# A change to a kernel

A Trainium2 kernel in raw Bass. Each change is traced through the code before it is run; then its result is given, and at the end why.

## The inputs

From the reference program:

~~~python
kernel_name = 'mk_gnn_ffn_d4_gnn_r32_4947c1'
~~~

The reference program's inputs, by name, type and shape:

~~~text
x: float32 [3125, 256]
src: int32 [50000]
dst: int32 [50000]
edge_weight: float32 [50000]
node_vec: float32 [3125]
L0_gnn_W: float32 [256, 256]
L0_ffn_gate_w: float32 [256, 8]
L0_ffn_gate_b: float32 [8]
L0_ffn_w1: float32 [8, 256, 1024]
L0_ffn_b1: float32 [8, 1024]
L0_ffn_w2: float32 [8, 1024, 256]
L0_ffn_b2: float32 [8, 256]
L1_gnn_W: float32 [3, 256, 256]
L1_gnn_b: float32 [3, 256]
L1_ffn_Wr: float32 [256, 8]
L1_ffn_W1s: float32 [256, 1024]
L1_ffn_b1s: float32 [1024]
L1_ffn_W2s: float32 [1024, 256]
L1_ffn_b2s: float32 [256]
L1_ffn_W1p: float32 [8, 256, 1024]
L1_ffn_b1p: float32 [8, 1024]
L1_ffn_W2p: float32 [8, 1024, 256]
L1_ffn_b2p: float32 [8, 256]
L2_gnn_W: float32 [256, 256]
L2_gnn_b: float32 [256]
L2_gnn_gamma: float32 [256]
L2_gnn_beta: float32 [256]
L2_ffn_router_w1: float32 [256, 128]
L2_ffn_router_b1: float32 [128]
L2_ffn_router_w2: float32 [128, 6]
L2_ffn_router_b2: float32 [6]
L2_ffn_expert_w1: float32 [6, 256, 256]
L2_ffn_expert_b1: float32 [6, 256]
L2_ffn_expert_w2: float32 [6, 256, 256]
L2_ffn_expert_b2: float32 [6, 256]
L2_ffn_expert_w3: float32 [6, 256, 256]
L2_ffn_expert_b3: float32 [6, 256]
L3_gnn_gat_w: float32 [256, 256]
L3_gnn_gat_a_src: float32 [4, 64]
L3_gnn_gat_a_tgt: float32 [4, 64]
L3_gnn_gat_b: float32 [256]
L3_gnn_ln_local_g: float32 [256]
L3_gnn_ln_local_b: float32 [256]
L3_gnn_ln_global_g: float32 [256]
L3_gnn_ln_global_b: float32 [256]
L3_gnn_ln2_g: float32 [256]
L3_gnn_ln2_b: float32 [256]
L3_gnn_in_proj_w: float32 [512, 256]
L3_gnn_conv_w: float32 [256, 4]
L3_gnn_conv_b: float32 [256]
L3_gnn_x_proj_w: float32 [48, 256]
L3_gnn_dt_proj_w: float32 [256, 16]
L3_gnn_dt_proj_b: float32 [256]
L3_gnn_A_log: float32 [256, 16]
L3_gnn_D_param: float32 [256]
L3_gnn_out_proj_w: float32 [256, 256]
L3_gnn_wl: float32 [256, 256]
L3_gnn_wg: float32 [256, 256]
L3_gnn_ff1_w: float32 [512, 256]
L3_gnn_ff1_b: float32 [512]
L3_gnn_ff2_w: float32 [256, 512]
L3_gnn_ff2_b: float32 [256]
L3_ffn_W1: float32 [256, 1024]
L3_ffn_b1: float32 [1024]
L3_ffn_Wg: float32 [1024, 8]
L3_ffn_bg: float32 [8]
L3_ffn_Wd: float32 [8, 1024, 256]
L3_ffn_bd: float32 [8, 256]
~~~

## The kernel

This version passes the check below. Parts that the changes do not touch are left out, as marked.

~~~python
from contextlib import ExitStack
import concourse.bass as bass
from concourse import mybir
ALU = mybir.AluOpType
ACT = mybir.ActivationFunctionType
F32 = mybir.dt.float32
BF16 = mybir.dt.bfloat16
I32 = mybir.dt.int32
U32 = mybir.dt.uint32
U16 = mybir.dt.uint16
F16 = mybir.dt.float16
F32R = mybir.dt.float32r
AX_X = mybir.AxisListType.X
RMAX = bass.bass_isa.ReduceOp.max
P = 128
N_NODES = 3125
D = 256
KD = D // P
NT = (N_NODES + P - 1) // P
NP = NT * P
LAST = N_NODES - (NT - 1) * P
G = 5
NG = NT // G
# ... lines 24 to 26 left out
RING = 16
HALF = RING // 2
ST = (SLOT_TILES + RING - 1) // RING * RING
SP_ = ST + RING
# ... lines 31 to 34 left out
HEADS, STATES, TAPS, RANK = 4, 16, 4, 16
CH = 400
NCH = NP // CH
TC = 640
NTC = NP // TC
STEP = RING // 2
STEPS = ST // STEP
ROW = D + HEADS
DEAD = NP - 1
PARTS = 3
ds, ts = bass.ds, bass.ts
# ... lines 46 to 61 left out
    def sb(self, name, shape, dt=F32):
        return self.ctx.enter_context(self.nc.sbuf_tensor(f"{self.name}_{name}", shape, dt))
# ... lines 64 to 71 left out
class RowDma:
    values = {}
    def __init__(self, nc, j, each):
        self.sem = nc.row_dma[j]
        self.start = self.values.get(j, 0)
        self.values[j] = self.start + each
    def wait(self, eng, count):
        eng.wait_ge(self.sem, self.start + count)
class Chain:
    def __init__(self, eng, sem):
        self.eng, self.sem, self.n = eng, sem, 0
    def __call__(self, ins):
        self.n += 1
        ins.then_inc(self.sem, 1)
# ... lines 86 to 90 left out
COLUMNS = 4
SCATTERED = 240
def load_constants(nc, k, edges):
    with Phase(nc, "init") as ph:
# ... lines 95 to 97 left out
        with nc.Block() as b:
# ... lines 99 to 105 left out
            def _(v):
# ... lines 107 to 116 left out
                v.tensor_scalar(k.lastmask[:, :], k.pnum[:, :], float(LAST), None, ALU.is_lt).then_inc(dv, 1)
# ... lines 118 to 139 left out
class SecondList:
    def __init__(self, nc, k, lists, rec):
        self.nc, self.k, self.lists, self.rec, self.issued = nc, k, lists, rec, 0
    def begin(self, ph, columns):
        first = self.issued
        self.columns = range(first, first + columns)
        self.counts = [sum(c // HALF % 2 == h for c in range(columns)) for h in range(2)]
        self.placed = [RowDma(self.nc, RING + h, 16 * self.counts[h]) for h in range(2)]
        self.onward = ph.sem("sl_onward")
        self.issued += columns
        self.sent = 0
# ... lines 151 to 157 stand in the diff
        g.memset(empty[:, :, 1].bitcast(F32), -1.0).then_inc(cleared, 1)
        g.wait_ge(cleared, 2)
        g.dma_start(self.rec.rearrange("(p t) w -> p (t w)", p=P), empty[:, :, :].rearrange("p t w -> p (t w)")).then_inc(self.filled.sem, 16)
        self.filled.wait(g, 16)
    def scatter(self, g, columns):
        k = self.k
        for n in range(self.sent, self.sent + columns):
            h, c = n // HALF % 2, self.columns[n]
            if n % HALF == 0 and n >= RING:
                self.placed[h].wait(g, 16 * HALF * (n // RING))
# ... lines 168 to 170 left out
    def finish(self, g):
        for placed, n in zip(self.placed, self.counts):
            placed.wait(g, 16 * n)
    def collect(self, g, ph):
        gi, kl, _, _ = self.lists
        got, back = ph.sb("sl_got", [P, ST, 2], I32), RowDma(self.nc, 3, 16)
# ... lines 177 to 180 left out
def sort_edges(nc, k, x, keys, wt, ns, by_src, by_dst, rec, vrow_dram, table, eps=1e-5):
    with Phase(nc, "es") as ph:
        xld, filled, back, vst = ph.sems("xld", 2, "hardware"), ph.sem("filled", "hardware"), ph.sem("back", "hardware"), ph.sem("vst", "hardware")
        stored = ph.sems("stored", G, "hardware")
        columns = [sum(c // HALF % 2 == h for c in range(SCATTERED)) for h in range(2)]
        placed, passed = [RowDma(nc, RING + h, 16 * columns[h]) for h in range(2)], ph.sem("passed")
        prepared, copied, dve, slots, split_keys = (ph.sem(n) for n in ("prepared", "copied", "dve", "slots", "split"))
        hot, ranked, counts, offsets, weighed, summed, marked, owned = (ph.sems(n, 2) for n in ("hot", "ranked", "counts", "offsets", "weighed", "summed", "marked", "owned"))
        oh_ready, used, hi_ready, lo_ready, away, drawn, moved_on = (ph.sem(n) for n in ("oh", "used", "hi", "lo", "away", "drawn", "onward"))
        valued, vturned, measured, rooted, root, rowed = (ph.sem(n) for n in ("valued", "vturned", "stats", "rooted", "root", "rowed"))
        C = EC - SCATTERED
# ... lines 192 to 216 left out
        with nc.Block() as b:
            @b.sync
            def _(sp):
                sp.dma_start(k.x[0:LAST, NT - 1, :], x[(NT - 1) * P:N_NODES, :]).then_inc(xld[1], 16)
                sp.wait_ge(prepared, 3)
                sp.dma_start(rec.rearrange("(p t) w -> p (t w)", p=P), empty[:, :, :].rearrange("p t w -> p (t w)")).then_inc(filled, 16)
                sp.dma_start(k.x[:, 0:NT - 1, :], x[0:(NT - 1) * P, :].rearrange("(t p) d -> p t d", p=P)).then_inc(xld[0], 16)
                for t in range(NT):
                    sp.wait_ge(rowed, t + 1)
                    sp.dma_start(table[ts(t, P), :], stage[:, t % G, :]).then_inc(stored[t % G], 16)
# ... lines 227 to 236 left out
            def _(g):
# ... lines 238 to 247 left out
                g.wait_ge(filled, 16)
                g.wait_ge(slots, 1)
                for c in range(SCATTERED):
                    if c % HALF == 0 and c >= RING:
                        placed[c // HALF % 2].wait(g, 16 * HALF * (c // RING))
# ... lines 253 to 255 left out
            def _(v):
# ... lines 257 to 264 left out
                def rank_step(q, j):
                    if j < NT:
                        v.tensor_scalar(oh[:, j, :], hi[:, q, :], k.iota[0:EP, j:j + 1], None, ALU.is_equal).then_inc(hot[q], 1)
# ... lines 268 to 270 left out
                def count(q):
# ... lines 272 to 274 left out
                    v.sem_inc(counts[q], 1)
# ... lines 276 to 301 left out
                def high_hots(n):
# ... lines 303 to 305 left out
                    v.tensor_tensor(ohhi[:, ts(n % HIGH, CHUNK), :], k.iota[0:EP, 0:NT].unsqueeze(1).broadcast_to([EP, CHUNK, NT]),
                                    spread(hi[:, n * CHUNK // EC, cols], NT), ALU.is_equal).then_inc(hi_ready, 1)
                def column(i):
                    at, col = i % COLUMNS, SCATTERED + i
# ... lines 310 to 313 left out
                    v.tensor_scalar(ohw[:, at, :], k.iota[0:EP, 0:P], lane[:, col:col + 1], wt[:, col:col + 1], ALU.is_equal, ALU.mult).then_inc(oh_ready, 1)
# ... lines 315 to 327 left out
                v.sem_inc(slots, 1)
# ... lines 329 to 342 left out
                for i in range(2, C):
# ... lines 344 to 384 left out
                    elif NORM0 < i <= NORM0 + NT:
# ... lines 386 to 388 left out
                        v.tensor_scalar(stage[:, t % G, :], k.x[:, t, :], mean[:, t:t + 1], rstd[:, t:t + 1], ALU.subtract, ALU.mult).then_inc(rowed, 1)
# ... lines 390 to 444 left out
            def _(pe):
                def offset(q):
                    pe.wait_ge(counts[q], 1)
# ... lines 448 to 454 left out
                def own(q):
# ... lines 456 to 465 left out
                def column(i):
# ... lines 467 to 486 left out
class NodeRanks:
# ... lines 488 to 494 left out
    def prepare(self, v):
        k = self.k
        v.memset(self.upto[:, 0:1], 0.0)
        v.tensor_tensor(self.earlier[:, :], k.ones[:, :], k.before[:, :], ALU.subtract).then_inc(self.ready, 1)
        v.wait_ge(self.ready, 1)
        v.tensor_tensor(self.earlier[:, :], self.earlier[:, :], k.ident[:, :], ALU.subtract).then_inc(self.ready, 1)
# ... lines 501 to 518 left out
def normalise(nc, name, k, scale=None, table=None, keep=False, dest=None, eps=1e-5, spill=None):
    with Phase(nc, name) as ph:
# ... lines 521 to 527 left out
        with nc.Block() as b:
            @b.vector
            def _(v):
# ... lines 531 to 547 left out
                with v.Fori(0, NG) as i:
                    for j in range(G):
# ... lines 550 to 554 left out
                        if dest is not None or table is not None:
                            v.tensor_scalar(stage[:, j, :], k.x[:, ds(t, 1), :].rearrange("p a d -> p (a d)"), mean[:, ds(t, 1)], rstd[:, ds(t, 1)],
                                            ALU.subtract, ALU.mult).then_inc(ready, 1)
# ... lines 558 to 561 left out
            def _(a):
                a.wait_ge(dve, NT + 7)
                a.activation(rstd[:, :], var[:, :], ACT.Sqrt).then_inc(root, 1)
                if dest is not None:
                    with a.Fori(0, NG) as i:
                        for j in range(G):
                            a.wait_ge(tdone[j], i + 1)
                            a.copy(dest[:, :, ds((i * G + j) * P, P)], pt[:, j, 0:D].rearrange("p (k n) -> p k n", k=KD)).then_inc(evac[j], 1)
# ... lines 570 to 593 left out
def load_tiles(eng, registers, own, first):
    eng.load(registers, own[0:1, ds(first, len(registers))])
    return [eng.snap(r, min_val=0, max_val=NT - 1) for r in registers]
class Tally:
    ROWS = 3
    GROUPS = 2 * (ST // RING) * ROWS
    WIDE = 4 * P
    BANKS = (NP + WIDE - 1) // WIDE
    BLANK = ST
    RING = 3
    EXACT = 4096
    MOST = 16
    SPARE = 64
    SHOWN = SPARE + MOST
# ... lines 608 to 614 stand in the diff
    MOST, SPARE, SHOWN = Tally.MOST, Tally.SPARE, Tally.SHOWN
    iters = ST // RING
    PAIRS = tuple((j, j + 1) for j in range(0, HALF, 2))
    TURN = ROWS * BANKS
    STEPS_BEFORE = tuple(TURN * (c + 1) // len(PAIRS) for c in range(len(PAIRS)))
    AHEAD = ((1, (0, 1, 2)),), ((2, (0, 1)),), ((2, (2,)), (3, (0,))), ((3, (1, 2)),)
    LAG = 2
    with Phase(nc, "at") as ph:
        staged, landed, passed = ph.sem("staged"), ph.row_dmas(RING, 16 * iters), ph.sem("passed")
        oh_ready, summed, added = ph.sem("oh"), ph.sem("summed"), ph.sem("added")
        chain, drawn, cleared, hot, counted, taken, numbered, stepped = (ph.sem(n) for n in ("chain", "drawn", "cleared", "hot", "counted", "taken", "numbered", "stepped"))
        stored, zeroed, crowded, ranked = ph.sems("stored", R, "hardware"), ph.sem("zeroed", "hardware"), ph.sem("crowded"), ph.sem("ranked")
        ix, near_by = ph.sb("ix", [P, RING], U32), ph.sb("near_by", [P, 2, RING])
        rows, oh = ph.sb("rows", [P, RING, D]), ph.sb("oh", [P, RING, P])
        heavy, order, lanes = ph.sb("heavy", [P, NT]), ph.sb("order", [P, NT]), ph.sb("lanes", [P, 1])
        which, prod, found = ph.sb("which", [P, NT, MOST]), ph.sb("prod", [P, NT, MOST]), ph.sb("found", [P, 3, SHOWN])
        ids, diag, base = ph.sb("ids", [P, 3, NT]), ph.sb("diag", [NT, NT]), ph.sb("base", [P, 2])
        number, near = ph.sb("number", [P, LEFT], I32), ph.sb("near", [P, LEFT], F16)
        part = ph.sb("part", [P, SP_], I32)
        right, left, none = (ph.sb(n, [P, SP_]) for n in ("right", "left", "none"))
        place, begun, slot = (ph.sb(n, [NT, SLOTS]) for n in ("place", "begun", "slot"))
        groups_i, groups, first, end, shift, final = (ph.sb(n, [NT, 1], I32 if n == "groups_i" else F32) for n in ("groups_i", "groups", "first", "end", "shift", "final"))
        column = ph.sb("column", [1, SLOTS], I32)
        ohr, ohl = ph.sb("ohr", [P, ROWS, ROWS, WIDE], BF16), ph.sb("ohl", [P, ROWS, ROWS, LEFT], BF16)
        new = k.y_raw[:, 0:ROWS * NP // 2].bitcast(U16).rearrange("p (u n) -> p u n", u=ROWS)
        snap = ph.sb("snap", [P, R, NP], U16)
        pc = ph.ps("pc", [P, BANKS + 1, 512])
        pm, sums = pc[:, BANKS, 0:P], (pc[:, BANKS, 0:D], pc[:, BANKS, D:2 * D])
        begin, spans = k.span[:, 0:1], k.span[:, 1:2]
        with nc.Block() as b:
            @b.gpsimd
            def _(g):
                g.iota(number[:, :], pattern=[[1, LEFT]], base=0, channel_multiplier=0).then_inc(numbered, 1)
                with g.Fori(0, iters) as i:
                    for j in range(RING):
                        if j % HALF == 0:
                            g.wait_ge(staged, 6 * i + 3 * (j // HALF) + 3)
                            g.sem_inc(passed, 1)
                        g.indirect_dma_start(rows[:, j, :], None, table,
                                             bass.IndirectOffsetOnAxis(ap=ix[:, j:j + 1], axis=0)).then_inc(landed[j].sem, 16)
                        if j % HALF == HALF - 1:
# ... lines 656 to 661 stand in the diff
                sp.dma_start(counts[GROUPS * P:(GROUPS + 1) * P, :], snap[:, R - 1, :]).then_inc(zeroed, 16)
                with sp.Fori(0, GROUPS // R) as i:
                    for u in range(R):
                        n = i * R + u
                        sp.wait_ge(stepped, n + ROWS + 1)
                        sp.sem_inc(passed, 1)
                        sp.dma_start(counts[ds(n * P, P), :], snap[:, u, :]).then_inc(stored[u], 16)
                for u in range(R):
                    sp.wait_ge(stored[u], 16 * (GROUPS // R))
            @b.vector
            def _(v):
                c = Chain(v, chain)
                v.tensor_copy(ix[:, :], gi[:, 0:RING]).then_inc(staged, 1)
                v.tensor_copy(near_by[:, 0, :], kl[:, 0:RING]).then_inc(staged, 1)
                v.tensor_copy(near_by[:, 1, :], wl[:, 0:RING]).then_inc(staged, 4)
                v.memset(snap[:, R - 1, :], 0).then_inc(stepped, ROWS)
                c(v.tensor_scalar(groups[:, :], spans, float(ROWS - 1), 683.0, ALU.add, ALU.mult))
# ... lines 679 to 715 left out
                v.memset(acc[:, :, :].rearrange("p k n -> p (k n)"), 0.0).then_inc(added, LAG)
# ... lines 717 to 721 left out
                def hots(n, u, columns, which_rows):
                    v.wait_ge(counted, BANKS * n + BANKS)
                    for j in which_rows:
                        v.tensor_scalar(ohr[:, u, j, :], near[:, 0:WIDE], right[:, ds(columns[j], 1)], None, ALU.is_equal).then_inc(hot, 1)
                        v.tensor_scalar(ohl[:, u, j, :], near[:, :], left[:, ds(columns[j], 1)], None, ALU.is_equal).then_inc(hot, 1)
                def add(i, h, pair):
                    first = i * RING + h * HALF + pair[0]
                    for j, tile in zip(pair, load_tiles(v, tile_numbers, own, first)):
                        v.wait_ge(summed, first + len(pair))
                        v.wait_ge(added, i * RING + h * HALF + j + LAG)
                        v.tensor_tensor(acc[:, :, ts(tile, P)], acc[:, :, ts(tile, P)],
                                        sums[j % 2].rearrange("p (k n) -> p k n", k=KD), ALU.add).then_inc(added, 1)
                def step(r, u, again=True):
                    m = r * ROWS + u
                    v.wait_ge(taken, BANKS * m + 2 * BANKS)
# ... lines 737 to 741 left out
                    v.tensor_tensor(snap[:, u, :], snap[:, (u - 1) % R, :], new[:, u, :], ALU.add).then_inc(stepped, 1)
                def half(i, h, start=0, end=False):
# ... lines 744 to 757 left out
                    now, later = slice(h * HALF, (h + 1) * HALF), ds(i * RING + RING + h * HALF, HALF)
                    v.tensor_copy(ix[:, now], gi[:, later]).then_inc(staged, 1)
                    v.tensor_copy(near_by[:, 0, now], kl[:, later]).then_inc(staged, 1)
                    v.tensor_copy(near_by[:, 1, now], wl[:, later]).then_inc(staged, 1)
# ... lines 762 to 795 left out
            def _(a):
                a.sem_inc(taken, BANKS)
                with a.Fori(0, GROUPS // ROWS) as i:
                    for u in range(ROWS):
# ... lines 800 to 802 left out
                        for q in range(BANKS):
                            w = Tally.width(q)
                            a.wait_ge(counted, BANKS * n + ROWS * BANKS + q + 1)
                            a.copy(new[:, u, q * WIDE:q * WIDE + w], pc[:, q, 0:w]).then_inc(taken, 1)
            @b.tensor
            def _(pe):
                pe.sem_inc(counted, ROWS * BANKS)
# ... lines 810 to 817 left out
                def count(n, u, q):
                    w = Tally.width(q)
                    pe.wait_ge(taken, BANKS * n + q + 1)
# ... lines 821 to 825 left out
                def add_up(i, h, pair):
                    for j in pair:
# ... lines 828 to 830 left out
                        pe.wait_ge(added, i * RING + h * HALF + pair[0] + LAG)
# ... lines 832 to 834 left out
                with pe.Fori(0, iters) as i:
                    for h in range(2):
                        step = 0
                        for c, pair in enumerate(PAIRS):
                            while step < STEPS_BEFORE[c]:
                                s, q = divmod(step, BANKS)
# ... lines 841 to 843 left out
                pe.wait_ge(crowded, 2)
                pe.matmul(pm[:, 16:16 + NT], k.ones[0:NT, :], diag[:, :], start=True, stop=True).then_inc(ranked, 1)
                pe.wait_ge(crowded, 3)
                for q in range(3):
# ... lines 848 to 859 stand in the diff
        met, kept, spread_out = RowDma(nc, 0, 16 * LAYERS), RowDma(nc, 1, 16 * NT * (LAYERS - 1)), RowDma(nc, 2, 48 if first else 16)
        xld = None if first else ph.sems("xld", len(parts), "hardware")
        diffed, looped, multiplied, summed, taken, transformed, freed, scaled, passed = (
            ph.sem(n) for n in ("diffed", "looped", "multiplied", "summed", "taken", "transformed", "freed", "scaled", "passed"))
        upper, halved, chain = (ph.sem(n) for n in ("upper", "halved", "chain"))
        cu, diff, tmp = ph.sb("cu", [P, R, W], U16), ph.sb("diff", [P, DIFFS, W], F32R), ph.sb("tmp", [P, 2, D])
        high, low = ph.sb("high", [P, NT, D], F32R), ph.sb("low", [P, NT, D], F32R)
        if not first:
            corr = ph.sb("corr", [SHOWN, NP], F16)
# ... lines 869 to 882 stand in the diff
                    yield n, s, n * NT + s
        with nc.Block() as b:
            @b.sync
# ... lines 886 to 899 stand in the diff
                    g.indirect_dma_start(k.y[0:SHOWN, NT - 1, :], None, table, bass.IndirectOffsetOnAxis(ap=k.heavy[:, 0:1], axis=0)).then_inc(met.sem, 16)
# ... lines 901 to 909 stand in the diff
                    g.dma_start(corr[SPARE:SHOWN, :], excess).then_inc(spread_out.sem, 16)
                    for n in range(1, len(parts) + 1):
                        g.wait_ge(xld[n - 1], 16)
                    g.indirect_dma_start(k.y[0:SHOWN, NT - 1, :], None, table, bass.IndirectOffsetOnAxis(ap=k.heavy[:, 0:1], axis=0)).then_inc(met.sem, 16)
                    second.scatter(g, columns[0])
                for l in range(1, LAYERS):
# ... lines 916 to 919 left out
                    g.indirect_dma_start(k.y[0:SHOWN, NT - 1, :], None, table, bass.IndirectOffsetOnAxis(ap=k.heavy[:, 0:1], axis=0)).then_inc(met.sem, 16)
                    second.scatter(g, columns[l])
                second.finish(g)
                if not first:
                    second.collect(g, ph)
            @b.scalar
            def _(a):
# ... lines 927 to 929 left out
                for i, l in enumerate(turned):
                    _, w, bias = layers[l]
                    a.dma_start(wsb[:, i, :, :], w.rearrange("(k p) n -> p k n", p=P)).then_inc(wld, 16)
                    a.dma_start(bb[:, i, :], bias.partition_broadcast(P)).then_inc(wld, 16)
                def split(l, s):
# ... lines 935 to 941 stand in the diff
                    a.copy(high[:, s, :], k.y[:, s, :]).then_inc(upper, 1)
# ... lines 943 to 963 stand in the diff
                v.sem_inc(diffed, R)
                def output(i, l, t):
                    w = turned.index(l)
                    v.wait_ge(transformed, i + 1)
# ... lines 968 to 973 left out
                    v.scalar_tensor_tensor(tmp[:, i % 2, :], rows, k.dinv[:, t:t + 1], bb[:, w, :], ALU.mult, ALU.add).then_inc(freed, 1)
                    v.wait_ge(freed, i + 1)
                    v.tensor_scalar(k.y[:, t, :], tmp[:, i % 2, :], 0.0, k.dinv[:, t:t + 1], ALU.max, ALU.mult).then_inc(scaled, 1)
                def halve(l, s):
# ... lines 978 to 984 stand in the diff
                        v.tensor_copy(column[:, :], column_i[:, :]).then_inc(chain, 1)
# ... lines 986 to 1044 stand in the diff
            @b.tensor
            def _(pe):
                def transform(n, j):
                    for i, l, t in outputs(n)[j:j + 1]:
                        pe.wait_ge(taken, BANKS * (n + 1))
                        if i == 0:
                            pe.wait_ge(wld, 32 * len(turned))
                        if i >= 4:
                            pe.wait_ge(freed, i - 3)
                        for q in range(KD):
# ... lines 1055 to 1065 stand in the diff
                        moving = diff[rows, m % DIFFS, ts(q % 2, H)]
                        pe.matmul(pa[:, q, 0:H], high[rows, s, ts(q // 2, P)], moving, start=s == 0, stop=False)
                        mm = pe.matmul(pa[:, q, 0:H], low[rows, s, ts(q // 2, P)], moving, start=False, stop=s == NT - 1)
# ... lines 1069 to 1077 stand in the diff
    return ap.unsqueeze(2).broadcast_to([ap.shape[0], ap.shape[1], n])
HOT = 8
def block_count(pairs, experts, size=BLOCK):
    n = (pairs + experts * (size - 1)) // size
    return n + n % 2
def logits(nc, name, k, hidden, w, bias, E, lg, act=None, w_in=None, b_in=None):
    C = NP // NG
    H = C // 2
    FT = hidden // P
    MB = min(4, 2 * FT)
    with Phase(nc, name) as ph:
# ... lines 1089 to 1100 left out
        with nc.Block() as b:
# ... lines 1102 to 1135 left out
            def _(a):
                a.sem_inc(mid_act, MB)
                a.wait_ge(ld, 16 * n_ld)
                with a.Fori(0, NG) as i:
                    if w_in is not None:
                        for h in range(2):
                            for f in range(FT):
                                a.wait_ge(mid, (2 * i + h) * FT + f + 1)
                                a.activation(hs[:, h, f, :], pm[:, (h * FT + f) % MB, 0:H], act, bias=bin_[:, f:f + 1]).then_inc(mid_act, 1)
                    a.wait_ge(mul, i + 1)
                    dst = lst[:, :].rearrange("e (h n) -> e h n", h=2)
                    if bias is not None:
                        a.activation(dst, pl[0:E, :, 0:H], ACT.Identity, bias=bsb[:, 0:1]).then_inc(evac, 1)
                    else:
                        a.copy(dst, pl[0:E, :, 0:H]).then_inc(evac, 1)
# ... lines 1151 to 1169 left out
class SharedExpert:
    HALF = G * P // 2
# ... lines 1172 to 1177 left out
        self.ph, self.py = ph.ps("sh_ph", [P, 2, 512]), ph.ps("sh_py", [P, 2, 512])
# ... lines 1179 to 1228 left out
def route(nc, name, k, lg, E, kind, nblocks, share=None, size=BLOCK, values=None, second=None, columns=0):
    C = {"capacity": 1, "top1": 1, "shared": 2, "soft2": 2}[kind]
# ... lines 1231 to 1239 left out
        before, tot, incl = (ph.sb(n, [P, N, EE]) for n in ("before", "tot", "incl"))
# ... lines 1241 to 1393 left out
def expert_blocks(nc, name, k, table, ybuf, nblocks, hidden, last, size=BLOCK, rank=False):
# ... lines 1395 to 1402 left out
    own = hidden[0][0].shape[0] > 1
    n_ld = 2 + 2 * (len(per) - own)
    common = [q for q, (w, _, _) in enumerate(hidden) if w.shape[0] == 1]
    with Phase(nc, name) as ph:
# ... lines 1407 to 1420 left out
        pt, phid, py = ph.ps("pt", [P, 2, 512]), ph.ps("phid", [P, NB, 512]), ph.ps("py", [P, 2, 512])
        ranks = NodeRanks(ph, k) if rank else None
        iters = nblocks // 2
        with nc.Block() as b:
# ... lines 1425 to 1442 left out
            def _(pe):
# ... lines 1444 to 1453 left out
                def block(i, s, more):
# ... lines 1455 to 1490 left out
            def _(a):
# ... lines 1492 to 1497 left out
                def block(i, s, more):
# ... lines 1499 to 1518 left out
            def _(v):
                v.sem_inc(ydone, 2)
                def outputs(i, s):
                    stored[s].wait(v, 16 * i)
                    v.wait_ge(loaded[s], 16 * n_ld * i + 16 * n_ld)
                    for n in range(NR):
                        v.wait_ge(ymul, (i * 2 + s) * NR + n + 1)
                        v.tensor_tensor(ys[:, s, n, :], py[:, (s * NR + n) % 2, 0:D], bls[:, s, :], ALU.add).then_inc(ydone, 1)
# ... lines 1527 to 1559 left out
    def __init__(self, acc, w, bias=None):
        self.acc, self.w, self.bias = acc, w, bias
# ... lines 1562 to 1598 left out
class Gathered:
    RING = 16
# ... lines 1601 to 1606 left out
        self.rows = ph.sb("rows", [P, self.RING, self.choices, D])
# ... lines 1608 to 1627 left out
def refresh(nc, name, k, source, scale=None, table=None, keep=False, dest=None, gate=None, spill=None, eps=1e-5):
    TB, SLOTS = 3, 2 * G
    with Phase(nc, name) as ph:
# ... lines 1631 to 1654 left out
        with nc.Block() as b:
# ... lines 1656 to 1726 left out
            def _(a):
# ... lines 1728 to 1731 left out
                def turned(g):
# ... lines 1733 to 1792 left out
def batch_norm(nc, k, gamma, beta, eps=1e-5):
    with Phase(nc, "bn") as ph:
# ... lines 1795 to 1799 left out
        with nc.Block() as b:
# ... lines 1801 to 1825 left out
            def _(v):
# ... lines 1827 to 1841 left out
                with v.Fori(0, NG) as i:
                    at = n + i * G * 3
# ... lines 1844 to 1862 left out
def affine_norm(nc, name, k, src, gain, bias, dest, eps=1e-5):
    with Phase(nc, name) as ph:
# ... lines 1865 to 1868 left out
        with nc.Block() as b:
# ... lines 1870 to 1874 left out
            def _(v):
# ... lines 1876 to 1892 left out
                with v.Fori(0, NG) as i:
                    rows = [dest[:, ds(i * G + j, 1), :].rearrange("p a d -> p (a d)") for j in range(G)]
                    at = n + i * G * m
# ... lines 1896 to 1939 left out
def join_paths(nc, k, w, lists, zs, kept, ys, refill, t2):
    F, own, ZR, RG, SLOTS = D // HEADS, lists[3], 3, 10, 4
    groups = [slice(g * G, g * G + G) for g in range(NG)]
    pairs = [range(t, min(t + 2, NT)) for t in range(0, NT, 2)]
    rows, held = k.rows, k.x
    with Phase(nc, "jp") as ph:
        zld, yld, stored = ph.sems("zld", ZR, "hardware"), ph.sems("yld", NG, "hardware"), ph.sems("stored", G, "hardware")
        wld, vld, refilled = ph.sem("wld", "hardware"), ph.sem("vld", "hardware"), ph.sem("refilled", "hardware")
        begun, risen, powered, told, chain, scaled = (ph.sem(n) for n in ("begun", "risen", "powered", "told", "chain", "scaled"))
# ... lines 1949 to 1960 left out
        with nc.Block() as b:
            @b.sync
            def _(sp):
# ... lines 1964 to 1970 left out
                ends = [max(c - ZR + 1, 0) * CH // P for c in range(NCH)]
# ... lines 1972 to 2221 left out
class GraphAttention:
# ... lines 2223 to 2225 left out
        self.k, self.table, self.kl_rows, self.ag = k, table, kl_rows, ag
        self.gi, self.kl, _, self.own = lists
        self.landed = ph.row_dmas(2, 16 * STEP * (STEPS // 2))
        self.near = ph.sems("at_near", 2, "hardware")
        self.picked, self.hot, self.turned_hot, self.looked, self.joined, self.topped = (ph.sem("at_" + n) for n in ("picked", "hot", "turned_hot", "looked", "joined", "topped"))
        self.turned, self.risen, self.told, self.held, self.powered, self.fallen = (ph.sem("at_" + n) for n in ("turned", "risen", "told", "held", "powered", "fallen"))
        self.weighed, self.summed, self.added, self.chain, self.passed, self.asked, self.went = (ph.sem("at_" + n) for n in ("weighed", "summed", "added", "chain", "passed", "asked", "went"))
        self.ix = ph.sb("at_ix", [P, 2, STEP], U32)
        self.rows, self.oh = ph.sb("at_rows", [P, RING, ROW]), ph.sb("at_oh", [P, RING, P])
# ... lines 2235 to 2238 left out
        self.pa, self.gl, self.pm = ph.ps("at_pa", [P, 2, 512]), ph.ps("at_gl", [P, 2, 256]), ph.ps("at_pm", [P, 512])
# ... lines 2240 to 2267 left out
    def scores(self, v, d, h):
        s = 2 * d + h
        n = self.prepared + s * self.CHAINED
        slots = self.rows[:, h * STEP:(h + 1) * STEP, D:ROW]
# ... lines 2272 to 2291 left out
    def add(self, v, d, h, tiles, which=range(STEP)):
# ... lines 2293 to 2341 left out
    def products(self, pe, d, h, which=range(STEP)):
# ... lines 2343 to 2358 left out
    def weigh(self, a, d, h, which=range(STEP)):
        a.wait_ge(self.powered, 2 * d + h + 3)
        F = D // HEADS
        for j in (h * STEP + n for n in which):
            for q in range(HEADS):
                part = self.rows[:, j, q * F:(q + 1) * F]
                ins = a.activation(part, part, ACT.Identity, scale=self.rows[:, j, D + q:D + q + 1])
            ins.then_inc(self.weighed, 1)
def project_heads(nc, k, w, heads, lists, table, xs, kl_rows):
    W = D + 2 * HEADS
    kl = lists[1]
    with Phase(nc, "tg") as ph:
        ld, mul, ready, done, passed = ph.sem("ld", "hardware"), ph.sem("mul"), ph.sem("ready"), ph.sem("done"), ph.sem("passed")
        stored, spilled, dve, turned, cast = ph.sems("stored", G, "hardware"), ph.sem("spilled", "hardware"), ph.sem("dve"), ph.sem("turned"), ph.sem("cast")
# ... lines 2373 to 2438 left out
def mamba_and_attention(nc, k, w, lists, kl_rows, drams):
    xs, zs, bc, table, y_kept = drams
    R = RANK + 2 * STATES
# ... lines 2442 to 2446 left out
    with Phase(nc, "mx") as ph:
# ... lines 2448 to 2470 left out
        neg, grown, multiplied, scanned, outed, summed, carried, closed, flushed, passed, passed_pe = (
# ... lines 2472 to 2474 left out
        with nc.Block() as b:
# ... lines 2476 to 2747 left out
            def _(v):
                ga.prepare(v)
                v.sem_inc(xput, 2)
                v.sem_inc(multiplied, 2 * KD)
# ... lines 2752 to 2854 left out
                def multiply(pair, c, s):
                    for o in range(KD):
                        v.wait_ge(b_landed[s], 16 * pair + 16)
                        v.wait_ge(summed, (pair * 2 + s) * KD + o + 1)
                        v.tensor_tensor(dbx[:, s, o, :], xc[:, o, ds(c * TC, TC)], bb[:, s, :], ALU.mult).then_inc(multiplied, 1)
                def scan(pair, state, s):
                    for o in range(KD):
                        n = (pair * 2 + s) * KD + o
                        v.wait_ge(grown, n + 1)
                        v.wait_ge(multiplied, n + 1 + 2 * KD)
                        v.wait_ge(carried, n + 1)
                        v.tensor_tensor_scan(da[:, s, o, :], da[:, s, o, :], dbx[:, s, o, :], last[:, o, ds(state, 1)], ALU.mult, ALU.add).then_inc(scanned, 1)
                def outputs(pair, s):
                    for o in range(KD):
                        v.wait_ge(scanned, (pair * 2 + s) * KD + o + 1)
                        v.wait_ge(c_landed[s], 16 * pair + 16)
                        v.tensor_tensor(dbx[:, s, o, :], da[:, s, o, :], cb[:, s, :], ALU.mult).then_inc(outed, 1)
# ... lines 2872 to 2899 left out
    xs, ys, zs, bc, table, kl_rows, x_kept, y_kept = drams
# ... lines 2901 to 2903 left out
        def sb(name, shape, dt=F32):
            return ctx.enter_context(nc.sbuf_tensor(name, shape, dt))
# ... lines 2906 to 2910 left out
            with nc.sbuf_tensor("rows", [P, NT, D], F32) as k.rows:
# ... lines 2912 to 2918 left out
def program(nc, a, out):
    k = Keep()
    with ExitStack() as ctx:
        def sb(name, shape, dt=F32):
            return ctx.enter_context(nc.sbuf_tensor(name, shape, dt))
# ... lines 2924 to 2930 left out
        k.ident, k.before, k.ones, k.onesmask = (sb(n, [P, P]) for n in ("ident", "before", "ones", "onesmask"))
# ... lines 2932 to 2934 left out
        by_src = (sb("s_gi", [P, SP_], U32), sb("s_kl", [P, SP_]), sb("s_wl", [P, SP_]), sb("s_own", [1, SP_], I32))
# ... lines 2936 to 2939 left out
        k.edge_to, k.edge_rec = sb("edge_to", [EP, EC], U32), sb("edge_rec", [EP, EC, 2], I32)
        k.span, k.final = sb("span", [NT, 2]), sb("final", [1, NT], I32)
        k.heavy, k.heavy_node = sb("heavy", [Tally.SHOWN, 3], U32), sb("heavy_node", [Tally.SHOWN, 1])
        k.block_expert = sb("block_expert", [1, MAX_BLOCKS], I32)
        ybuf = dram("ybuf", (MAX_BLOCKS * BLOCK, D))
        RowDma.values.clear()
        nc.row_dma = [ctx.enter_context(nc.semaphore(f"row_dma{j}", n)) for j, n in enumerate(ROW_DMAS)]
        table = dram("table", (NP, D))
        rec = dram("rec", (P * ST, REC), I32)
        xs, ys, heads = dram("xs", (NP, D)), dram("ys", (NP, D)), dram("heads", (NP, ROW))
        x_kept, y_kept, kl_rows = dram("x_kept", (P, NT, D)), dram("y_kept", (P, NT, D)), dram("kl_rows", (SP_ * P,), BF16)
        counts, excess = dram("counts", ((Tally.GROUPS + 1) * P, NP), U16), dram("excess", (Tally.MOST, NP), F16)
        zs, bc, vrow = dram("zs", (P, KD, NP)), dram("bc", (2 * STATES, NP)), dram("vrow", (NP,))
        def edges(v):
            return v.rearrange("(p c) -> p c", c=EC)
# ... lines 2955 to 2962 stand in the diff
        refresh(nc, "c1", k, Gathered(ybuf[0:16 * BLOCK, :], 1), scale=k.dinv, table=table, keep=True)
        dense_layers(nc, "a2", k, counts, excess, table, [("next", a["L1_gnn_W"][0], a["L1_gnn_b"][0]), ("next", a["L1_gnn_W"][1], a["L1_gnn_b"][1]), ("sums", None, None)], second, (80, 80, 80))
        refresh(nc, "t22", k, Transformed(k.t, a["L1_gnn_W"][2], a["L1_gnn_b"][2]), table=table, keep=True, dest=k.t, gate=(a["L1_ffn_Wr"], None, 8, k.lg[:, :, 0:8]))
        nb = block_count(2 * N_NODES, 8)
        route(nc, "r3", k, k.lg[:, :, 0:8], 8, "shared", nb, share=[a["L1_ffn_" + n][8] for n in ("W1", "b1", "W2", "b2")], second=second, columns=85)
        expert_blocks(nc, "e3", k, table, ybuf, nb, [(a["L1_ffn_W1"], a["L1_ffn_b1"], ACT.Gelu)], (a["L1_ffn_W2"], a["L1_ffn_b2"]))
        refresh(nc, "c3", k, Gathered(ybuf[0:nb * BLOCK, :], 2), scale=k.dinv, table=table)
        dense_layers(nc, "a4", k, counts, excess, table, [("keep", a["L2_gnn_WT"], a["L2_gnn_b"])], second, (EC - second.issued,), first=False)
# ... lines 2971 to 3023 left out
~~~

## The check

Each version is built for the chip and then run in the instruction-level simulator with its race detector on. The run must end, and the outputs must be finite and agree with the reference within bounds. A version can fail by a data race, a semaphore race, a deadlock, NaN or inf, wrong values, a read of memory that it has not written, or a refusal by the build. The simulator fills memory that was never written with NaN and refuses most reads of bytes that still belong to an earlier tile.

## Change 1, to the kernel above

~~~diff
--- before.py
+++ after.py
@@ -151,7 +151,7 @@
     def fill(self, g, ph):
         gi, kl, _, _ = self.lists
         empty, cleared = ph.sb("sl_empty", [P, ST, 2], I32), ph.sem("sl_cleared")
-        self.filled = RowDma(self.nc, 3, 16)
+        self.filled = RowDma(self.nc, RING, 16)
         g.memset(gi[:, ST:SP_], 0)
         g.memset(kl[:, ST:SP_], -1.0)
         g.memset(empty[:, :, 0], DEAD).then_inc(cleared, 1)
@@ -608,7 +608,7 @@
     @classmethod
     def width(cls, a):
         return min(cls.WIDE, NP - a * cls.WIDE)
-def sum_and_count(nc, k, lists, table, acc, counts):
+def sum_and_count(nc, k, lists, table, acc, counts, second):
     gi, kl, wl, own = lists
     ROWS, GROUPS, WIDE, BANKS, R = Tally.ROWS, Tally.GROUPS, Tally.WIDE, Tally.BANKS, Tally.RING
     SLOTS, LEFT = GROUPS * ROWS, BANKS * P
@@ -656,6 +656,7 @@
                             for m in range(j + 1 - HALF, j + 1):
                                 g.tensor_scalar(oh[:, m, :], k.iota[:, 0:P], near_by[:, 0, m:m + 1], near_by[:, 1, m:m + 1],
                                                 ALU.is_equal, ALU.mult).then_inc(oh_ready, 1)
+                second.fill(g, ph)
             @b.sync
             def _(sp):
                 sp.wait_ge(stepped, ROWS)
@@ -848,12 +849,13 @@
                     mm = pe.matmul(pm[0:SHOWN, 64 + q:65 + q], found[:, q, :], k.ones[:, 0:1], start=True, stop=True)
                 mm.then_inc(ranked, 1)
 def dense_layers(nc, name, k, counts, excess, table, layers, second, columns, first=True):
-    W, R, DIFFS, EARLY, LATE, BEHIND = NP // NG, 5, 4, 3, 8, 10
-    H, TILES, BANKS = W // 2, G, 2 * KD
+    SPANS = ((0, 7), (7, 13), (13, 19), (19, NT))
+    W, R, DIFFS, EARLY, LATE, BEHIND = 7 * P, 5, 3, 3, 8, 10
+    TURNS, BANKS, FIRST_LEFT = len(SPANS), 2 * KD, SPANS[-1][0]
     MOST, SPARE, SHOWN = Tally.MOST, Tally.SPARE, Tally.SHOWN
     parts = ((0, 1), (1, 5), (5, 15), (15, NT))
     LAYERS = len(layers)
-    PASSES = LAYERS * NG
+    PASSES = LAYERS * TURNS
     turned = [l for l, (mode, _, _) in enumerate(layers) if mode != "sums"]
     with Phase(nc, name) as ph:
         near, wld = ph.sems("near", R, "hardware"), ph.sem("wld", "hardware")
@@ -869,14 +871,19 @@
         else:
             ends = ph.sb("ends", [SHOWN, 2, NP], U16)
             corr = ends[:, 0, :].bitcast(F16)
-            column_i, column = ph.sb("column_i", [SHOWN, W], I32), ph.sb("column", [SHOWN, W])
+            column = ph.sb("column", [SHOWN, W])
             whole, own, near_by = ph.sb("whole", [SHOWN, W]), ph.sb("own", [SHOWN, W]), ph.sb("near_by", [SHOWN, W], F32R)
+            column_i = whole[:, :].bitcast(I32)
         second.begin(ph, sum(columns))
         wsb, bb = ph.sb("w", [P, len(turned), KD, D]), ph.sb("bb", [P, len(turned), D])
         pa, pz = ph.ps("pa", [P, BANKS, 512]), ph.ps("pz", [P, 4, 512])
         def outputs(n):
-            l, p = divmod(n, NG)
-            return [(turned.index(l) * NT + p * TILES + j, l, p * TILES + j) for j in range(TILES)] if l in turned else []
+            l, p = divmod(n, TURNS)
+            return [(turned.index(l) * NT + t, l, t) for t in range(*SPANS[p])] if l in turned else []
+        def columns_of(p):
+            return slice(SPANS[p][0] * P, SPANS[p][1] * P)
+        def width(p):
+            return (SPANS[p][1] - SPANS[p][0]) * P
         def steps():
             for n in range(PASSES):
                 for s in range(NT):
@@ -886,14 +893,14 @@
             def _(sp):
                 numbers = [sp.alloc_register(f"{name}_final{j}") for j in range(R)]
                 with sp.Fori(0, LAYERS) as l:
-                    with sp.Fori(0, NG) as p:
+                    for p in range(TURNS):
                         for s in range(NT):
                             if s % R == 0:
                                 sp.load(numbers, k.final[0:1, s:s + R])
                                 slots = [sp.snap(r, min_val=0, max_val=Tally.GROUPS - 1) for r in numbers]
-                            sp.wait_ge(diffed, (l * NG + p) * NT + s + 2)
+                            sp.wait_ge(diffed, (l * TURNS + p) * NT + s + 2)
                             sp.sem_inc(passed, 1)
-                            sp.dma_start(cu[:, s % R, :], counts[ds(slots[s % R] * P, P), ds(p * W, W)]).then_inc(near[s % R], 16)
+                            sp.dma_start(cu[:, s % R, 0:width(p)], counts[ds(slots[s % R] * P, P), columns_of(p)]).then_inc(near[s % R], 16)
             @b.gpsimd
             def _(g):
                 if first:
@@ -901,9 +908,8 @@
                     for q in range(2):
                         g.indirect_dma_start(ends[:, q, :], None, counts, bass.IndirectOffsetOnAxis(ap=k.heavy[:, 1 + q:2 + q], axis=0)).then_inc(spread_out.sem, 16)
                     g.iota(column_i[:, :], pattern=[[1, W]], base=0, channel_multiplier=0).then_inc(chain, 1)
-                    second.fill(g, ph)
                     second.scatter(g, columns[0])
-                    g.wait_ge(chain, 2 + 6 * NG)
+                    g.wait_ge(chain, 2 + 6 * TURNS)
                     g.dma_start(excess, corr[SPARE:SHOWN, :]).then_inc(spread_out.sem, 16)
                     spread_out.wait(g, 48)
                 else:
@@ -935,7 +941,7 @@
                     if l == 0 and not first and s in [t for t, _ in parts]:
                         a.wait_ge(xld[[t for t, _ in parts].index(s)], 16)
                     if l:
-                        a.wait_ge(multiplied, NT * (l * NG - 1) + s + 1)
+                        a.wait_ge(multiplied, NT * (l * TURNS - 1) + s + 1)
                         a.wait_ge(scaled, (l - 1) * NT + s + 1)
                     if s == NT - 1:
                         met.wait(a, 16 * (l + 1))
@@ -943,21 +949,22 @@
                 for s in range(NT):
                     split(0, s)
                 for n in range(PASSES):
-                    l, p = divmod(n, NG)
+                    l, p = divmod(n, TURNS)
                     if l and p == 0:
-                        for s in range(NT - TILES, NT):
+                        for s in range(FIRST_LEFT, NT):
                             split(l, s)
-                    if l + 1 < LAYERS and p == NG - 1:
-                        for s in range(NT - TILES):
+                    if l + 1 < LAYERS and p == TURNS - 1:
+                        for s in range(FIRST_LEFT):
                             split(l + 1, s)
                     if l:
-                        a.wait_ge(transformed, outputs(n - NG)[-1][0] + 1)
+                        a.wait_ge(transformed, outputs(n - TURNS)[-1][0] + 1)
+                    at, H = SPANS[p][0] * P, width(p) // 2
                     for q in range(BANKS):
                         if q < BANKS - 1:
                             a.wait_ge(summed, n * (BANKS - 1) + q + 1)
                         else:
                             a.wait_ge(multiplied, NT * (n + 1))
-                        a.copy(k.t[:, q // 2, p * W + q % 2 * H:p * W + (q % 2 + 1) * H], pa[:, q, 0:H]).then_inc(taken, 1)
+                        a.copy(k.t[:, q // 2, at + q % 2 * H:at + (q % 2 + 1) * H], pa[:, q, 0:H]).then_inc(taken, 1)
                 a.wait_ge(wld, 32 * len(turned))
             @b.vector
             def _(v):
@@ -978,7 +985,7 @@
                     v.wait_ge(upper, l * NT + s + 1)
                     v.tensor_tensor(low[:, s, :], k.y[:, s, :], high[:, s, :].bitcast(F32), ALU.subtract).then_inc(halved, 1)
                 def exceed(p, q):
-                    rows, now = slice(SPARE, SHOWN), slice(p * W, (p + 1) * W)
+                    rows, now, w = slice(SPARE, SHOWN), columns_of(p), width(p)
                     if p == 0 and q == 0:
                         v.wait_ge(chain, 1)
                         spread_out.wait(v, 32)
@@ -986,59 +993,60 @@
                     at = 2 + 6 * p
                     v.wait_ge(chain, at + q)
                     if q == 0:
-                        v.tensor_tensor(whole[rows, :], ends[rows, 0, now], ends[rows, 1, now], ALU.subtract).then_inc(chain, 1)
+                        v.tensor_tensor(whole[rows, 0:w], ends[rows, 0, now], ends[rows, 1, now], ALU.subtract).then_inc(chain, 1)
                     elif q == 1:
-                        v.tensor_scalar(own[rows, :], column[rows, :], float(p * W), k.heavy_node[rows, 0:1], ALU.add, ALU.is_equal).then_inc(chain, 1)
+                        v.tensor_scalar(own[rows, 0:w], column[rows, 0:w], float(SPANS[p][0] * P), k.heavy_node[rows, 0:1], ALU.add, ALU.is_equal).then_inc(chain, 1)
                     elif q == 2:
-                        v.tensor_copy(near_by[rows, :], whole[rows, :]).then_inc(chain, 1)
+                        v.tensor_copy(near_by[rows, 0:w], whole[rows, 0:w]).then_inc(chain, 1)
                     elif q == 3:
-                        v.tensor_tensor(near_by[rows, :], near_by[rows, :].bitcast(F32), own[rows, :], ALU.add).then_inc(chain, 1)
+                        v.tensor_tensor(near_by[rows, 0:w], near_by[rows, 0:w].bitcast(F32), own[rows, 0:w], ALU.add).then_inc(chain, 1)
                     elif q == 4:
-                        v.tensor_tensor(whole[rows, :], whole[rows, :], near_by[rows, :].bitcast(F32), ALU.subtract).then_inc(chain, 1)
+                        v.tensor_tensor(whole[rows, 0:w], whole[rows, 0:w], near_by[rows, 0:w].bitcast(F32), ALU.subtract).then_inc(chain, 1)
                     else:
-                        v.tensor_tensor(corr[rows, now], whole[rows, :], own[rows, :], ALU.add).then_inc(chain, 1)
+                        v.tensor_tensor(corr[rows, now], whole[rows, 0:w], own[rows, 0:w], ALU.add).then_inc(chain, 1)
                 v.wait_ge(wld, 32 * len(turned))
                 loops = 0
                 for n, s, m in steps():
-                    l, p = divmod(n, NG)
+                    l, p = divmod(n, TURNS)
                     rows = slice(0, P if s < NT - 1 else SPARE)
                     v.wait_ge(near[s % R], 16 * (m // R + 1))
                     if m >= DIFFS:
                         v.wait_ge(multiplied, m - DIFFS + 1)
-                    own_tile = s // TILES == p
+                    w, own_tile = width(p), SPANS[p][0] <= s < SPANS[p][1]
                     if first and l == 0 and NT - BEHIND <= s < NT - BEHIND + 6:
                         exceed(p, s - NT + BEHIND)
                     if s == NT - 1:
                         if first:
-                            v.wait_ge(chain, 8 + 6 * min(n, NG - 1))
+                            v.wait_ge(chain, 8 + 6 * min(n, TURNS - 1))
                         else:
                             spread_out.wait(v, 16)
-                        v.tensor_copy(diff[SPARE:SHOWN, m % DIFFS, :], corr[SPARE:SHOWN, p * W:(p + 1) * W]).then_inc(looped, 1)
+                        v.tensor_copy(diff[SPARE:SHOWN, m % DIFFS, 0:w], corr[SPARE:SHOWN, columns_of(p)]).then_inc(looped, 1)
                         loops += 1
                         v.wait_ge(looped, loops)
                     if s:
-                        ins = v.tensor_tensor(diff[rows, m % DIFFS, :], cu[rows, s % R, :], cu[rows, (s - 1) % R, :], ALU.subtract)
+                        ins = v.tensor_tensor(diff[rows, m % DIFFS, 0:w], cu[rows, s % R, 0:w], cu[rows, (s - 1) % R, 0:w], ALU.subtract)
                     else:
-                        ins = v.tensor_copy(diff[:, m % DIFFS, :], cu[:, 0, :])
+                        ins = v.tensor_copy(diff[:, m % DIFFS, 0:w], cu[:, 0, 0:w])
                     ins.then_inc(looped if own_tile else diffed, 1)
                     if own_tile:
                         loops += 1
-                        block = diff[rows, m % DIFFS, ts(s % TILES, P)]
+                        block = diff[rows, m % DIFFS, ts(s - SPANS[p][0], P)]
                         v.wait_ge(looped, loops)
                         v.tensor_tensor(block, block.bitcast(F32), k.ident[rows, :], ALU.add).then_inc(diffed, 1)
-                    if n and LATE <= s < LATE + TILES:
+                    if n and LATE <= s:
                         for o in outputs(n - 1)[s - LATE:s - LATE + 1]:
                             output(*o)
                     if l == 0 and p == 0:
                         halve(0, s)
-                    if l + 1 < LAYERS and p == NG - 1 and s >= BEHIND:
+                    if l + 1 < LAYERS and p == TURNS - 1 and s >= BEHIND:
                         halve(l + 1, s - BEHIND)
                     if l and p == 0:
-                        if s < TILES:
-                            halve(l, NT - BEHIND + s)
-                        elif NT - BEHIND <= s < NT - BEHIND + TILES - 1:
-                            halve(l, s + TILES)
-                        elif s == NT - TILES + 1:
+                        left = NT - BEHIND
+                        if left + s < FIRST_LEFT:
+                            halve(l, left + s)
+                        elif left <= s and FIRST_LEFT + s - left < NT - 1:
+                            halve(l, FIRST_LEFT + s - left)
+                        elif s == NT - 4:
                             halve(l, NT - 1)
                 for o in outputs(PASSES - 1):
                     output(*o)
@@ -1055,11 +1063,11 @@
                             mm = pe.matmul(pz[:, i % 4, 0:D], k.t[:, q, ts(t, P)], wsb[:, turned.index(l), q, :], start=q == 0, stop=q == KD - 1)
                         mm.then_inc(transformed, 1)
                 for n, s, m in steps():
-                    l, p = divmod(n, NG)
+                    l, p = divmod(n, TURNS)
                     if p == 0:
                         pe.wait_ge(halved, l * NT + s + 1)
                     pe.wait_ge(diffed, m + 1 + R)
-                    rows = slice(0, P if s < NT - 1 else SHOWN)
+                    rows, H = slice(0, P if s < NT - 1 else SHOWN), width(p) // 2
                     for q in range(BANKS):
                         if n and s == 0:
                             pe.wait_ge(taken, BANKS * (n - 1) + q + 1)
@@ -1069,9 +1077,9 @@
                         if s == NT - 1 and q < BANKS - 1:
                             mm.then_inc(summed, 1)
                     mm.then_inc(multiplied, 1)
-                    if n and EARLY <= s < EARLY + TILES:
+                    if n and EARLY <= s:
                         transform(n - 1, s - EARLY)
-                for j in range(TILES):
+                for j in range(len(outputs(PASSES - 1))):
                     transform(PASSES - 1, j)
 BLOCK = 2 * P
 def spread(ap, n):
@@ -2955,8 +2963,8 @@
         with nc.sbuf_tensor("src", [EP, EC], I32) as src, nc.sbuf_tensor("dst", [EP, EC], I32) as dst, nc.sbuf_tensor("wt", [EP, EC], F32) as wt, nc.sbuf_tensor("ns", [P, NT], F32) as ns:
             load_constants(nc, k, ((src, edges(a["src"])), (dst, edges(a["dst"])), (wt, edges(a["edge_weight"])), (ns, a["node_vec"])))
             sort_edges(nc, k, a["x"], (src, dst), wt, ns, by_src, by_dst, rec, vrow, table)
-        sum_and_count(nc, k, by_src, table, k.t, counts)
         second = SecondList(nc, k, by_dst, dram("rec_dst", (P * ST, 2), I32))
+        sum_and_count(nc, k, by_src, table, k.t, counts, second)
         refresh(nc, "t0", k, Transformed(k.t, a["L0_gnn_WT"]), table=table, keep=True, dest=k.t, gate=(a["L0_ffn_gate_w"], a["L0_ffn_gate_b"], 8, k.lg[:, :, 0:8]))
         route(nc, "r1", k, k.lg[:, :, 0:8], 8, "capacity", 16, values=vrow)
         expert_blocks(nc, "e1", k, table, ybuf, 16, [(a["L0_ffn_w1"], a["L0_ffn_b1"], ACT.Relu)], (a["L0_ffn_w2"], a["L0_ffn_b2"]), rank=True)
~~~

### Trace

1. The hunks, in order.
- `fill`: the completion semaphore goes from `row_dma[3]` to `row_dma[RING]`, which is index 16.
- `sum_and_count`: new argument `second`. `second.fill(g, ph)` is appended to the gpsimd stream after its `Fori`, so `sl_empty` and `sl_cleared` now live in phase "at".
- `dense_layers` constants: five passes of 640 columns become four spans of 7, 6, 6 and 6 tiles. `W`=896, `DIFFS` 4→3, `TURNS`=4, `FIRST_LEFT`=19.
- `column_i` becomes a bitcast of `whole`. New helpers `columns_of` and `width`; the body of `outputs` changes.
- sync: the `p` loop is unrolled and widths vary. gpsimd: `fill` is removed and the chain total is 2+6·4.
- scalar, vector, tensor: pass counts, widths, split and halve schedules, transform and output windows.
- `program`: `second` is built before `sum_and_count`.

2. Semaphore index 16. In phase "at", `landed` is `ph.row_dmas(RING, ...)`, which by its argument is indices 0..15, so index 3 would be shared with gathers. Could index 16 be shared too? `sort_edges` takes `RING + h` with `16 * columns[h]`. SCATTERED=240 gives 120 columns per half, so the recorded value becomes 1920. `fill` then starts at 1920 and waits for 1936. Later `begin` in a2 builds `placed` with start 1936, because `RowDma` advances `values` in trace order and `fill` is traced first. Nothing printed increments index 16 in "at". The Trainium skill's DMA page wants the full increment of 16 awaited; `self.filled.wait(g, 16)` does that, before any scatter on the same gpsimd stream.

3. Moved fill: who else touches its bytes? It writes `gi` and `kl` of `by_dst` in ST:SP_, plus `rec_dst`. Phase "at" uses `by_src`. `rec_dst` belongs to `SecondList` alone, and its scatters begin in a2. `by_dst` exists already, since `sort_edges` receives it. Both memsets of `empty` increment `cleared`, and `g.wait_ge(cleared, 2)` precedes the DMA. The call sits after the `Fori`, so it runs once.

4. Space. "at" gains ST·8 bytes; the total cannot be formed from the printed lines. In a2: `cu` 6400→8960, `diff` 10240→10752, five 2560-byte arrays become four of 3584 (+1536). That is +4608 less ST·8 for the removed `empty`, a small growth. a4 has none of `ends`, `whole`, `own`, `near_by`. PSUM: `H` is at most 448 fp32, inside a 512 bank; 4+4 banks as before.

5. `column_i` on top of `whole`. Does `exceed` overwrite the iota before it is copied? The iota makes chain 1; `v.wait_ge(chain, 1)`, then the copy to `column` makes it 2. At p=0, q=0 the wait is `at + q` = 2, so the subtract into `whole` follows the copy. For p=1 the first wait is 8, which is q=5 of p=0 done. The last value is 26, matching `2 + 6 * TURNS`. `corr` overlays `ends[:, 0, :]`, but q=5 writes only columns that q=0 of the same p already read; the spans cover 0..3200, so `excess` is fully written.

6. `cu` ring. Step m loads slot s%5 (NT=25, so slot = m%5 across passes) after diffed ≥ m+2. With the initial 5, that means diffs 0..m-4 are done: exactly the two readers of load m-5. `near` expects 16·(m//5+1) with one load in flight per slot. At a width change, s=0 reads only `cu[:, 0, 0:w]`, and later s read two slots of the same pass, so no stale columns are read.

7. `diff` ring with three slots. Vector waits for multiplied ≥ m-2, meaning step m-3 is finished, the last user of slot m%3. PE waits for diffed ≥ m+6, so diff m is complete. Own tiles use `looped` first and `diffed` once, hence one increment per step. Block offset s−SPANS[p][0] is 0..6 for p=0 and 0..5 otherwise, inside w.

8. Can seven outputs and `DIFFS`=3 deadlock PE against vector? PE runs transform j at s=3+j; vector runs output j at s=8+j. Transform j=4 at s=7 needs output j=0, which vector issues at s=8 after needing only step 5 multiplied; PE has already issued step 7. j=6 at s=9 needs output 2, from vector s=10, needing step 7. Both proceed. Transforms 0..3 of the next pass need outputs finished by s=14 of this pass. Slices past the end are empty. In the tail, a4 has six outputs; transform j=4 waits for output 0, which vector's trailing loop supplies.

9. Layer turnover. In p=3, ACT splits tiles 0..18 of l+1. Split 18 needs step 18 of this pass multiplied and output 18 scaled; tiles 13..18 are output at vector s=8..13 of that pass. Vector halves tiles 0..14 at s=10..24, then 15..18 at s=0..3 of the next pass. Tiles 19..24 are scaled at s=8..13 there; halves 19..23 come at s=15..19, and 24 at s=21. The order is 0..24 without gap or repeat, so `halved` keeps its meaning. PE step 19 needs halve 19, done at vector s=15; step 24 needs the halve at s=21, where vector requires step 18. Does vector s=21 wait on something behind itself? Split 24 needs `met`, from a gather whose preceding lines are left out and unchanged; tile 24's output precedes it at s=13. No printed cycle.

10. Overwriting `high`, `low` and `k.t`. `split` waits for multiplied NT·(4l−1)+s+1, the last read of that tile in the old layer; `halve` waits on `upper`, so `low` inherits this. ACT waits for the last transform of `outputs(n - TURNS)`, nonempty because layers 0 and 1 are turned. `k.t` destinations are `at + q%2·H`, matching the moving slices `ts(q % 2, H)`. `pa` is reused at s=0 only after `taken` ≥ 4(n−1)+q+1; `summed` counts three per pass, unchanged.

11. Sync unrolling: `numbers` is reloaded every five steps and snapped anew before use, as within one former pass; 100 snaps stand in one loop body instead of 25. How the builder allots registers for them is not shown, so this stays a residual risk. The DMA shapes agree: [128, w] on both sides.

12. Weighing. Counts, ring depths, aliases and schedules all agree on four spans. The riskiest new access is `whole` under `column_i`, closed by `v.wait_ge(chain, at + q)` at value 2; next is the shorter `diff` ring, closed by `v.wait_ge(multiplied, m - DIFFS + 1)`. Space in "at" and unseen lines keep some doubt. The forecast is a pass.

Verdict before the run: it passes the check (chance of passing: 82 in 100).

### Result

The version passed the check. It also gave the right result on a Trainium2 chip.

## Why change 1 passed

A near version failed with a semaphore race:

~~~text
SemaphoreRace: Pool (I-5065) increments semaphore 103:row_dma3 from 416 to 432 and is not ordered after PE (I-6956)'s wait for it >= 416, which can be met by Pool (I-5001) (incremented it to 416) and also by this update: on hardware the wait may pass after either.
~~~

From that version to this one:

~~~diff
--- before.py
+++ after.py
@@ -152,5 +152,5 @@
         gi, kl, _, _ = self.lists
         empty, cleared = ph.sb("sl_empty", [P, ST, 2], I32), ph.sem("sl_cleared")
-        self.filled = RowDma(self.nc, 3, 16)
+        self.filled = RowDma(self.nc, RING, 16)
         g.memset(gi[:, ST:SP_], 0)
         g.memset(kl[:, ST:SP_], -1.0)
~~~

The risky point is where `second.fill(g, ph)` now runs: at the end of the gpsimd stream in phase "at", whose gathers increment `landed[j].sem`, with `landed` taken by `ph.row_dmas(RING, 16 * iters)`. The line that keeps it right is `self.filled = RowDma(self.nc, RING, 16)`.

The near version left index 3 there. Its message shows PE waiting on `row_dma3` for 416, Pool I-5001 raising it to 416, and Pool I-5065 raising it to 432, not ordered after that wait. The message names no line, but the two versions differ only in the semaphore that the DMA in `fill` raises, and the gathers still raise index 3 in the version that passed; so I-5065 is the DMA in `fill`. The rule comes from the message: a later increment that can also meet a wait must be ordered after it or after the increments that the wait counted. The Trainium skill's DMA page gives the danger: with two DMAs in flight on one semaphore, one's counts can fill the other's. The near version on a chip: not run.

Index 16 was last used in `sort_edges` by `RowDma(nc, RING + h, ...)`, whose printed waits are on `g`. `fill` starts at 1920 and waits for 1936 on `g` too; `begin`, traced later, starts at 1936.

Before the change `fill` ran in the later `dense_layers` phase, so index 3 was likely protected by the phase boundary, whose code is left out.

The trace in hindsight. The forecast was right. Step 2 decided it: index 3 shared with the gathers, index 16 free in "at", values 1920 and 1936. It did not name the PE wait that the message shows, and the line of that wait is left out. Recounted: 120 columns give 1920; space +4608; chain ends at 26; halves run 0 to 24; 100 snaps against 25. Steps 4 and 11 left the space in "at" and the register allotment open; the passing build settles both. Step 9 left the lines before the `met` gather unseen; the passing run shows no deadlock there.

To carry over. When a DMA that increments a shared, counted semaphore is moved into another phase, check which engines there still wait on that semaphore index and whether the new increment is ordered after their last wait or after the increments which that wait counted.
